# A change to a kernel

A Trainium2 kernel in raw Bass. Each change is traced through the code before it is run; then its result is given, and at the end why.

## The inputs

From the reference program:

~~~python
kernel_name = 'mk_gnn_preln_d4_gnn_r16_9e0f8b'
~~~

The reference program's inputs, by name, type and shape:

~~~text
x: float32 [6250, 96]
src: int32 [100000]
dst: int32 [100000]
L0_gnn_qW: float32 [96, 96]
L0_gnn_kW: float32 [96, 96]
L0_gnn_vW: float32 [96, 96]
L1_gnn_W: float32 [96, 96]
L1_gnn_b: float32 [96]
L3_gnn_W1: float32 [96, 96]
L3_gnn_b1: float32 [96]
L3_gnn_W2: float32 [96, 96]
L3_gnn_b2: float32 [96]
~~~

## The kernel

This version passes the check below. Parts that the changes do not touch are left out, as marked.

~~~python
from contextlib import ExitStack
import concourse.bass as bass
from concourse import mybir
ALU = mybir.AluOpType
ACT = mybir.ActivationFunctionType
AX = mybir.AxisListType
F32, F16, BF16, F8 = mybir.dt.float32, mybir.dt.float16, mybir.dt.bfloat16, mybir.dt.float8e4
I32, U16, U8 = mybir.dt.int32, mybir.dt.uint16, mybir.dt.uint8
P = 128
NODES, EDGES, D, HEADS = 6250, 100000, 96, 4
DH = D // HEADS
TILES = -(-NODES // P)
LAST = NODES - (TILES - 1) * P
GROUP = 2 * P
GROUPS = -(-NODES // GROUP)
# ... lines 16 to 18 left out
RUN = 36
TWOS_RUN = RUN // 2
EVEN = TILES // 4 * 4
NORMED = 4
CAP = P * RUN
SCAN = 125
COLS = EDGES // SCAN
STRIDE = 16
CHUNK = 5
CHUNKS = GROUPS // CHUNK
# ... lines 29 to 31 left out
EARLY = (CHUNKS - 1) * CHUNK
# ... lines 33 to 38 left out
BODIES = TILES // RING
# ... lines 40 to 48 left out
EPS_LN, EPS_ATT, EPS_MSG = 1e-5, 1e-8, 1e-7
STEPS, ALPHA, BETA = 10, 0.1, 0.9
THETA = BETA ** STEPS + ALPHA * sum(BETA ** i for i in range(STEPS))
class Sig:
    def __init__(self, k, name, start=0):
        self.sem = k.top.enter_context(k.nc.semaphore(name))
        self.base = start
# ... lines 56 to 58 left out
    def at(self, n):
        return self.base + n
class Again(Sig):
    def __init__(self, k, old, n):
        self.sem, self.base = old.sem, n
# ... lines 64 to 68 left out
    def at(self, X, e):
        return X * self.per + (e + 1 + self.base)
class Kernel:
    def __init__(self, nc, top):
        self.nc, self.top, self.sigs = nc, top, []
        self.v, self.a, self.pe, self.pool, self.sp = nc.vector, nc.scalar, nc.tensor, nc.gpsimd, nc.sync
    def sig(self, name, start=0):
        return Sig(self, name, start)
    def buf(self, ctx, name, shape, dt):
        return ctx.enter_context(self.nc.sbuf_tensor(name, shape, dt))
    def bank(self, ctx, name, dt=F32):
        return ctx.enter_context(self.nc.psum_tensor(name, [P, 2048 // mybir.dt.size(dt)], dt))
    def settle(self, eng):
        eng.sem_inc(self.spare.sem, 1)
# ... lines 83 to 88 left out
def tiles_of(b):
    return slice(b * RING, (b + 1) * RING)
def signals(k):
    k.spare = k.sig("spare")
# ... lines 93 to 101 stand in the diff
    k.bound_in = k.sig("bound_in")
    k.rows_t, k.rows_sb, k.kv_zero = (k.sig(x) for x in ("rows_t", "rows_sb", "kv_zero"))
    k.rows_out = [k.sig(f"rows_out{h}") for h in range(2)]
    k.prepared = k.sig("prepared")
    k.bt, k.val, k.counted, k.before, k.same, k.prod, k.ranked, k.rank, k.hot_r, k.placed, k.slots_out = (
        k.sig(x) for x in ("bt", "val", "counted", "before", "same", "prod", "ranked", "rank", "hot_r", "placed",
                           "slots_out"))
    k.codes, k.decoded, k.planes = k.sig("codes"), k.sig("decoded"), k.sig("planes")
    k.base1, k.full_s, k.full_ps, k.filled_s = (k.sig(x) for x in ("base1", "full_s", "full_ps", "filled_s"))
    attention_signals(k)
    k.most_s, k.most_ps, k.verdict = (k.sig(x) for x in ("most_s", "most_ps", "verdict"))
def constants_and_loads(k, x_in, dst_in, ws):
# ... lines 114 to 119 stand in the diff
        pool.iota(k.count1[:], [[1, P]], base=1, channel_multiplier=0,
                  allow_small_or_imprecise_dtypes=True).then_inc(k.const_raw.sem, 1)
        pool.wait_ge(k.const_raw.sem, k.const_raw.at(1))
        pool.affine_select(out=k.ident[:], in_=k.ident[:], compare_op=ALU.not_equal, fill=1.0, base=0,
                           pattern=[[-1, P]], channel_multiplier=1)
        pool.affine_select(out=k.tri[:], in_=k.ones[:], compare_op=ALU.is_gt, fill=0.0, base=0,
# ... lines 126 to 136 left out
    def scalar():
# ... lines 138 to 142 left out
        for b_, w, bias in zip(k.wl, (w1, w31, w32), (b1, b31, b32)):
            a.dma_start(b_[0:D, :], w).then_inc(k.params_in.sem, 16)
            a.dma_start(b_[D:D + 1, :], bias.rearrange("(a n) -> a n", a=1)).then_inc(k.params_in.sem, 16)
    gpsimd(), vector(), scalar(), sync()
def load_edges(k, src_in, dst_in):
    v, a, pe, pool, sp = k.v, k.a, k.pe, k.pool, k.sp
    with ExitStack() as ctx:
        below = k.buf(ctx, "below", [SCAN, GROUPS], F32)
# ... lines 151 to 166 stand in the diff
            some = k.dall[:].rearrange("p (e s) -> p e s", s=STRIDE)[:, :, 0]
            v.tensor_tensor(less[:], under(some, GROUPS), over(bound[:], COLS // STRIDE), ALU.is_lt).then_inc(k.below.sem, 1)
            v.wait_ge(k.below.sem, k.below.at(1))
            v.tensor_reduce(below[:], less[:], AX.X, ALU.add).then_inc(k.below.sem, 1)
            v.wait_ge(k.first_ps.sem, k.first_ps.at(1))
# ... lines 172 to 178 stand in the diff
                    norm.scale(turn - 2)
                if 1 <= turn <= NORMED:
                    norm.variance(turn - 1)
                if turn < NORMED:
                    norm.center(turn)
        def tensor():
            pe.wait_ge(k.consts.sem, k.consts.at(1))
# ... lines 186 to 192 stand in the diff
            for g in range(early):
                load(a, g, k.ed, dst_in)
            for turn in range(NORMED + 1):
                if turn >= 1:
                    norm.deviation(turn - 1)
                if turn < NORMED:
                    norm.square(turn)
                for g in range(early + a_turn * turn, min(early + a_turn * (turn + 1), GROUPS)):
                    load(a, g, k.ed, dst_in)
        def sync():
            sp.wait_ge(k.first.sem, k.first.at(2))
            for g in range(GROUPS):
# ... lines 205 to 216 stand in the diff
        self.mean, self.var, self.rstd = k.col
    def center(self, b):
        k, v, t = self.k, self.k.v, tiles_of(b)
        v.tensor_reduce(self.mean[:, t], k.X[:, t, :], AX.X, ALU.add).then_inc(k.ln_sum.sem, 1)
        v.wait_ge(k.ln_sum.sem, k.ln_sum.at(b + 1))
        v.tensor_scalar(self.mean[:, t], self.mean[:, t], 1.0 / D, None, ALU.mult).then_inc(k.ln_mean.sem, 1)
        v.wait_ge(k.ln_mean.sem, k.ln_mean.at(b + 1))
        v.tensor_tensor(k.H[:, t, :], k.X[:, t, :], over(self.mean[:, t], D), ALU.subtract).then_inc(k.ln_cen.sem, 1)
    def square(self, b):
        k, a, t = self.k, self.k.a, tiles_of(b)
        a.wait_ge(k.ln_cen.sem, k.ln_cen.at(b + 1))
        a.square(k.T[:, t, :], k.H[:, t, :]).then_inc(k.ln_sq.sem, 1)
    def variance(self, b):
# ... lines 230 to 241 stand in the diff
        v.reciprocal(self.rstd[:, t], self.rstd[:, t]).then_inc(k.ln_rstd.sem, 1)
        v.wait_ge(k.ln_rstd.sem, k.ln_rstd.at(b + 1))
        v.scalar_tensor_tensor(k.H[:, t, :], k.H[:, t, :], 0.0, over(self.rstd[:, t], D),
# ... lines 245 to 251 stand in the diff
    def __init__(self, k, spare):
        super().__init__(k)
        self.spare = spare
    def of(self, turn):
        b = NORMED + turn // self.STEPS
        return (b, turn % self.STEPS) if b < BODIES else (None, None)
    def columns(self, turn):
        k, v = self.k, self.k.v
        b, step = self.of(turn)
        if step == 1:
# ... lines 262 to 275 stand in the diff
        if step is None:
            return
        if step == 3:
            return self.deviation(b)
        tiles = range(RING * b, RING * b + RING)
        if step == 0:
            for t in tiles:
                x = a.activation(k.H[:, t, :], k.X[:, t, :], ACT.Copy, accum_out=self.mean[:, t:t + 1])
            x.then_inc(k.ln_sum.sem, 1)
        if step == 1:
            a.wait_ge(k.ln_mean.sem, k.ln_mean.at(b + 1))
            for t in tiles:
                x = a.activation(k.H[:, t, :], k.X[:, t, :], ACT.Identity, bias=self.mean[:, t:t + 1])
            x.then_inc(k.ln_cen.sem, 1)
        if step == 2:
# ... lines 291 to 297 stand in the diff
                x = a.activation(k.H[:, t, :], k.H[:, t, :], ACT.Relu, scale=self.rstd[:, t:t + 1])
# ... lines 299 to 305 stand in the diff
        for turn in range(BODIES + 2):
            if turn >= 2:
                norm.scale(turn - 2)
# ... lines 309 to 313 left out
        for turn in range(BODIES + 1):
# ... lines 315 to 320 left out
class Linear:
    def __init__(self, k, ctx, name, src, w, cols, bias, finish):
        self.k, self.src, self.w, self.cols, self.finish = k, src, w, cols, finish
        self.rows_in = D + 1 if bias else D
# ... lines 325 to 351 left out
    def outputs(self, i, eng):
        k = self.k
        for j in range(RING):
            t = RING * i + j
            eng.wait_ge(k.lin_mm.sem, k.lin_mm.at(t + 1))
# ... lines 357 to 361 left out
def linear(k, name, src, w, cols, bias, eng, finish):
    with ExitStack() as ctx:
        lin = Linear(k, ctx, name, src, w, cols, bias, finish)
# ... lines 365 to 370 left out
        def scalar_and_finish():
            for i in range(BODIES):
                lin.copies(i)
                if eng is k.a and i:
                    lin.outputs(i - 1, k.a)
            if eng is k.a:
# ... lines 377 to 381 left out
        if eng is k.v:
# ... lines 383 to 386 left out
class Folded:
# ... lines 388 to 425 left out
    def output(self, b, h):
        k, n = self.k, 2 * b + h
        j0, j1 = self.PARTS[h]
        eng, finish = self.finish[b // BODIES]
        eng.wait_ge(k.lin_mm.sem, k.lin_mm.at(n + 1))
# ... lines 431 to 444 left out
class Projection:
    PAIR = 2
    def __init__(self, k, ctx):
        self.k = k
        k.q2 = k.H[:].bitcast(F16)
# ... lines 450 to 455 left out
    def squares(self):
# ... lines 457 to 459 left out
        pe.matmul(self.turned[:, 0:3 * D], k.ones[0:D, :], self.w2[:], start=True, stop=True).then_inc(k.q_unit_ps.sem, 1)
    def roots(self):
# ... lines 462 to 468 left out
        a.sqrt(unit[:], unit[:]).then_inc(k.q_root.sem, 1)
    def units(self):
# ... lines 471 to 473 left out
        v.tensor_scalar(unit[:].bitcast(I32), unit[:].bitcast(I32), EXPONENT, None, ALU.bitwise_and).then_inc(k.q_unit.sem, 1)
# ... lines 475 to 490 left out
        pool.memset(k.kv[:, TILES:BTILES, :, :], 0.0).then_inc(k.kv_zero.sem, 1)
# ... lines 492 to 494 left out
    def transposes(self, g):
# ... lines 496 to 498 left out
        pe.wait_ge(k.ln_h.sem, k.ln_h.at(self.tiles(g)[-1] // RING + 1))
        for n, t in enumerate(self.tiles(g)):
            x = pe.transpose(self.turned[0:D, n * P:(n + 1) * P], k.H[:, t, :], k.ident[:])
# ... lines 502 to 521 left out
    def high(self, g):
        k, a = self.k, self.k.a
        a.wait_ge(k.lin_mm.sem, k.lin_mm.at(g + 1))
        a.wait_ge(k.x_plus.sem, k.x_plus.at(self.tiles(g)[-1] // RING + 1))
# ... lines 526 to 534 left out
    def end(self):
        k = self.k
        for e in (k.v, k.a, k.pe, k.pool, k.sp):
            e.wait_ge(k.q_lo.sem, k.q_lo.at(GROUPS))
            e.wait_ge(k.q_per.sem, k.q_per.at(5))
            e.wait_ge(k.kv_zero.sem, k.kv_zero.at(2))
        for s in (k.lin_tr, k.lin_copied, k.lin_mm):
            s.base += GROUPS
def load_slot_rows(k, tile, e):
    g0 = (e % CHUNKS) * CHUNK
    part, g0 = (0, g0) if g0 < EARLY else (1, g0 - EARLY)
# ... lines 546 to 548 left out
def bucket_edges(k, projection):
    v, a, pe, pool, sp = k.v, k.a, k.pe, k.pool, k.sp
    with ExitStack() as ctx:
        of_rows = k.rows[:].rearrange("p h c i e -> p (h c i e)")
        ti, valid, rel = (of_rows[:, 2 * i * GROUPS * RUN:2 * (i + 1) * GROUPS * RUN].bitcast(dt).rearrange(
            "p (g r) -> p g r", r=RUN) for i, dt in enumerate((I32, F32, F32)))
        base = k.buf(ctx, "base", [P, GROUPS], F32)
# ... lines 556 to 567 left out
        before = [k.buf(ctx, f"before{i}", [P, TILES, 2], BF16) for i in range(2)]
# ... lines 569 to 571 left out
        parts = ((0, EARLY), (EARLY, GROUPS))
        rows16 = [k.buf(ctx, f"rows16_{h}", [P, 2, BTILES, g1 - g0], F16) for h, (g0, g1) in enumerate(parts)]
        identh = k.buf(ctx, "identh", [P, P], F16)
        warm = k.buf(ctx, "warm", [P, 1], F32)
# ... lines 576 to 580 left out
        half_d, lower = (spare[:, (2 + i) * GROUPS * RUN:(3 + i) * GROUPS * RUN].bitcast(I32).rearrange(
# ... lines 582 to 590 left out
        norm = LateNorm(k, flat(k.ed[:])[:, 0:RING * D].bitcast(F32).rearrange("p (t d) -> p t d", d=D))
# ... lines 592 to 598 left out
        def vector():
            projection.squares()
            v.tensor_scalar(count0_2[:], over(k.count1[:], 2), 1.0, None, ALU.subtract)
# ... lines 602 to 607 stand in the diff
            v.tensor_scalar(half_d, k.ed[:], P, 8, ALU.bitwise_and, ALU.logical_shift_left)
            projection.roots()
            v.wait_ge(k.prepared.sem, k.prepared.at(1))
            v.tensor_scalar(valid, rel, float(GROUP - 1), None, ALU.is_le).then_inc(k.prepared.sem, 1)
# ... lines 612 to 619 left out
            v.scalar_tensor_tensor(lower, lower, float(FIRST_D * P), k.es[:], ALU.add, ALU.add).then_inc(k.prepared.sem, 1)
            v.wait_ge(k.prepared.sem, k.prepared.at(7))
            v.tensor_copy(tile_odd[:, :, 0:2 * RUN - 1], tile0[:, :, 1:2 * RUN]).then_inc(k.prepared.sem, 1)
            v.wait_ge(k.prepared.sem, k.prepared.at(8))
# ... lines 624 to 641 stand in the diff
            v.tensor_reduce(k.filled[:], pc[0:1, 0:2], AX.X, ALU.add).then_inc(k.filled_s.sem, 1)
        def decode(h):
            of = slice(*parts[h])
# ... lines 645 to 658 left out
        def planes(h):
            of = slice(*parts[h])
            bits = placed[:, :, of].bitcast(U16)
            v.wait_ge(k.decoded.sem, k.decoded.at(2 * h + 1))
            v.tensor_copy(k.slots[:, 0, :, of], rows16[h][:, 0, :, :]).then_inc(k.planes.sem, 1)
            v.tensor_scalar(k.slots[:, 2, :, of], second[:, :, of], 1.0, None, ALU.max).then_inc(k.planes.sem, 1)
            v.tensor_scalar(k.slots[:, 1, :, of], bits, 11, HIGH_D - 1, ALU.logical_shift_right,
                            ALU.bitwise_and).then_inc(k.planes.sem, 1)
            v.tensor_scalar(k.slots[:, 3, :, of], bits, 7, LOW_D - 1, ALU.logical_shift_right,
                            ALU.bitwise_and).then_inc(k.planes.sem, 1)
# ... lines 669 to 701 left out
                                count0_2[:].unsqueeze(1).to_broadcast([P, third // 2, P, 2]),
                                ranks[:, r0:r0 + third // 2, :, :], ALU.is_equal).then_inc(k.hot_r.sem, 1)
        def gpsimd():
# ... lines 705 to 712 stand in the diff
                    tensor_rank(turn - 1)
                if turn < GROUPS:
                    tensor_count(turn)
# ... lines 716 to 720 left out
                if turn > EARLY:
                    turn_early(turn - EARLY - 1)
# ... lines 723 to 727 left out
            pe.matmul(pc[0:1, 0:2], k.ones[:, 0:1], k.full[:], start=True, stop=True).then_inc(k.full_ps.sem, 1)
# ... lines 729 to 774 left out
        def scalar():
            for turn in range(GROUPS + 1):
# ... lines 777 to 782 left out
                if turn < GROUPS:
                    a.wait_ge(k.counted.sem, k.counted.at(turn + 1))
                    if turn >= 2:
                        a.wait_ge(k.prod.sem, k.prod.at(2 * (turn - 2) + 1))
# ... lines 787 to 792 stand in the diff
                if turn < GROUPS:
                    projection.high(turn)
                i = turn - EARLY - 1
                if 0 <= 8 * i < n_early:
# ... lines 797 to 803 stand in the diff
            of = k.slot_rows[0:m, h * n_early + n0:h * n_early + n1, :].rearrange("p (x i) e -> p i x e", i=2)
            for i in range(2):
                sp.dma_start(to[i][0:m, n0 // 2:n1 // 2, :], of[:, i, :, :]).then_inc(k.rows_out[h].sem, 16)
# ... lines 807 to 818 left out
        for e in (v, a, pe, pool, k.sp):
            e.wait_ge(k.rows_out[0].sem, k.rows_out[0].at(64))
            e.wait_ge(k.planes.sem, k.planes.at(8))
            e.wait_ge(k.filled_s.sem, k.filled_s.at(1))
def attention_signals(k):
# ... lines 824 to 833 left out
    k.added, k.added2 = k.sig("added"), k.sig("added2")
    k.row_out, k.col_out = ([Beat(k, f"at_{x}{b}", n) for b in range(2)] for x, n in (("row_out", 16 * CHUNKS + 16), ("col_out", 16)))
    k.out_c = Beat(k, "at_out_c", 2 * UP)
    k.av_set = k.sig("av_set")
def attention_and_adjacency(k, ctx):
# ... lines 839 to 858 left out
    bits = rowsum[:].bitcast(I32)
# ... lines 860 to 895 left out
    def sync_step(X, c, first=False, chunks=CP):
# ... lines 897 to 967 left out
    def vector_step(X, c, first=False, chunks=CP):
# ... lines 969 to 1010 left out
    def gpsimd_step(X, c, first=False, chunks=CP):
# ... lines 1012 to 1065 left out
    def tensor_step(X, c, first=False, chunks=CP):
# ... lines 1067 to 1082 left out
    def exponent(X, e):
# ... lines 1084 to 1086 left out
        a.activation(wv[i][:, :, D:D + HEADS], sc[i][:].rearrange("p (g h) -> p g h", h=HEADS), ACT.Exp,
                     scale=k.score_unit[:]).then_inc(k.exped.sem, 1)
# ... lines 1089 to 1110 left out
    def scalar_step(X, c, first=False, chunks=CP):
# ... lines 1112 to 1124 left out
    def paired(eng, step, lag=LAG, meanwhile=None):
        for c in range(lag):
            step(0, c, first=True)
        with eng.Fori(0, PAIRS - 1) as X:
            for c in range(lag, CP):
                step(X, c)
            for c in range(lag):
                step(X + 1, c)
        for c in range(lag, last_chunks + lag + 1):
            step(PAIRS - 1, c, chunks=last_chunks)
            if meanwhile and c == last_chunks + 1:
                meanwhile()
    def vector():
# ... lines 1138 to 1147 left out
        v.tensor_scalar(k.filled[:], k.filled[:], float(EDGES), None, ALU.is_equal).then_inc(k.most_s.sem, 1)
# ... lines 1149 to 1159 left out
        norm.scale(0)
    def first_norm():
        t = tiles_of(0)
# ... lines 1163 to 1166 left out
    def gpsimd():
        paired(pool, gpsimd_step)
        pool.wait_ge(k.normed.sem, k.normed.at(PAIRS - 1, last_tiles - 1))
        for b in range(1, BODIES):
            t = tiles_of(b)
            pool.tensor_tensor(k.X[:, t, :], k.X[:, t, :], k.R[:, t, :], ALU.add).then_inc(k.added2.sem, 1)
    def scalar():
        paired(a, scalar_step, meanwhile=lambda: norm.square(0))
        norm.deviation(0)
        a.wait_ge(k.ln_h.sem, k.ln_h.at(1))
        a.activation(k.T[:, tiles_of(0), :], k.H[:, tiles_of(0), :], ACT.Exp).then_inc(k.exps.sem, 1)
    norm = Norm(k)
# ... lines 1179 to 1184 left out
def verdict(k):
    v, pe = k.v, k.pe
    with ExitStack() as ctx:
# ... lines 1188 to 1199 left out
        return k.nc.values_load(fits[0:1, 0:1], min_val=0, max_val=1)
def dense_signals(k):
    k.ring_in = [k.sig(f"ring{r}") for r in range(RING)]
    k.used, k.free, k.done = k.sig("used", RING - 1), k.sig("free", RING), k.sig("done", RING)
    k.w2_set, k.unit_root, k.shrunk = (k.sig(x) for x in ("w2_set", "unit_root", "shrunk"))
    k.u_set, k.exps, k.prods, k.hi, k.res, k.lo, k.hi2, k.res2, k.lo2 = (
        k.sig(x) for x in ("u_set", "exps", "prods", "hi", "res", "lo", "hi2", "res2", "lo2"))
    k.low, k.sums, k.den_ok, k.inv, k.msg = (k.sig(x) for x in ("low", "sums", "den_ok", "inv", "msg"))
    k.agg = k.sig("agg", 1)
    k.deg0, k.deg_sqrt, k.deg_rec, k.deg_end = (k.sig(x) for x in ("deg0", "deg_sqrt", "deg_rec", "deg_end"))
    k.begun, k.part = k.sig("begun"), k.sig("part")
    k.z_sum, k.uf, k.u_hi, k.u_res, k.u_ready = (k.sig(x) for x in ("z_sum", "uf", "u_hi", "u_res", "u_ready"))
    k.ended, k.scaled = k.sig("ended"), k.sig("scaled")
    k.unit, k.unit_ps, k.per_unit = (k.sig(x) for x in ("unit", "unit_ps", "per_unit"))
    k.x_out = k.sig("x_out")
def edge_signals(k):
    k.e_all, k.e_in, k.e_ix, k.e_row = (k.sig(x) for x in ("e_all", "e_in", "e_ix", "e_row"))
    k.e_rel, k.e_hot = k.sig("e_rel", 1), k.sig("e_hot", 1)
    k.e_sum, k.e_acc = k.sig("e_sum", 1), k.sig("e_acc", 1)
# ... lines 1219 to 1221 left out
class Blocks:
# ... lines 1223 to 1261 left out
    def sync(self, ended=None, early=0):
        n = len(self.U) * BODIES
        for i in range(n):
            self.loads(i, 0 if i else early)
# ... lines 1266 to 1278 left out
def softmax_dense(k, ps, bank, Y, Ua):
    v, a, pe = k.v, k.a, k.pe
    with ExitStack() as ctx:
# ... lines 1282 to 1287 left out
        norm = Norm(k)
# ... lines 1289 to 1293 left out
        def vector():
# ... lines 1295 to 1310 left out
            for i in range(BODIES):
                v.wait_ge(k.agg.sem, k.agg.at(i))
                tiles = tiles_of(i)
                for h, (j0, j1) in enumerate(Folded.PARTS):
# ... lines 1315 to 1322 left out
                    den, num, eps, inverse = (x[:, j0:j1] for x in (dn[:, :, 0, :], dn[:, :, 1, :], e[:], inv[:]))
# ... lines 1324 to 1332 left out
                    v.tensor_tensor(num, num, eps, ALU.add).then_inc(k.msg.sem, 1)
# ... lines 1334 to 1356 left out
        def remainders(b):
            t = tiles_of(b)
# ... lines 1359 to 1362 left out
        def scalar():
            for b in range(BODIES):
                t = tiles_of(b)
                if b:
                    a.wait_ge(k.ln_h.sem, k.ln_h.at(b + 1))
                    a.activation(k.T[:, t, :], k.H[:, t, :], ACT.Exp).then_inc(k.exps.sem, 1)
# ... lines 1369 to 1375 left out
                a.activation(U[:, t, D:2 * D], k.T[:, t, :], ACT.Copy, scale=LO)
                a.wait_ge(k.res2.sem, k.res2.at(b + 1))
                a.activation(U[:, t, 3 * D:4 * D], Y[:, t, :], ACT.Copy, scale=LO).then_inc(k.lo2.sem, 1)
# ... lines 1379 to 1383 left out
        def scalar_sums():
            for i in range(BODIES):
                for j in range(RING):
                    a.wait_ge(k.free.sem, k.free.at(RING * i + j + 1 - RING))
                    a.wait_ge(k.done.sem, k.done.at(RING * i + j + 1))
                    a.activation(lo[:, j, :, :], halves(ps[j])[:, :, 1, :], ACT.Copy, scale=1.0 / LO).then_inc(k.low.sem, 1)
                tiles = tiles_of(i)
                a.wait_ge(k.deg0.sem, k.deg0.at(i + 1))
                a.sqrt(k.rc[:, tiles], k.rc[:, tiles]).then_inc(k.deg_sqrt.sem, 1)
# ... lines 1393 to 1399 left out
                a.activation(Ua[:, tiles, D:2 * D], k.T[:, tiles, :], ACT.Copy, scale=LO).then_inc(k.u_ready.sem, RING)
# ... lines 1401 to 1434 left out
        scalar(), vector(), scalar_sums(), tensor(), blocks.sync(early=1), first_loads()
# ... lines 1436 to 1444 left out
def degree_columns(k, unit, rc_is_there=False):
    v, a = k.v, k.a
    columns = (k.g, k.dinv) if rc_is_there else (k.g, k.dinv, k.rc)
    def vector():
# ... lines 1449 to 1452 left out
        for n, t in enumerate(columns):
            v.wait_ge(k.deg_sqrt.sem, k.deg_sqrt.at(n + 1))
            v.reciprocal(t[:], t[:]).then_inc(k.deg_rec.sem, 1)
        v.wait_ge(k.deg_rec.sem, k.deg_rec.at(len(columns)))
# ... lines 1457 to 1462 left out
    def scalar():
        for n, t in enumerate(columns):
            a.wait_ge(k.deg0.sem, k.deg0.at(n + 1))
            a.sqrt(t[:], t[:]).then_inc(k.deg_sqrt.sem, 1)
# ... lines 1467 to 1469 left out
def relu_to_h(k):
    return lambda t, ps: k.a.activation(k.H[:, t, :], ps, ACT.Relu)
def relu_add_to_x(k):
    return lambda t, ps: k.v.scalar_tensor_tensor(k.X[:, t, :], ps, 0.0, k.X[:, t, :], ALU.max, ALU.add)
def begin(k, b):
    v, t = k.v, tiles_of(b)
    v.wait_ge(k.ln_h.sem, k.ln_h.at(b + 1))
    v.scalar_tensor_tensor(k.T[:, t, :], k.H[:, t, :], SCALE, over(k.rc[:, t], D), ALU.mult, ALU.mult).then_inc(k.begun.sem, 1)
    v.wait_ge(k.begun.sem, k.begun.at(b + 1))
    v.tensor_scalar(k.H[:, t, :], k.T[:, t, :], ALPHA, None, ALU.mult).then_inc(k.part.sem, 1)
def end_appnp(k, b):
    v, t = k.v, tiles_of(b)
    v.tensor_tensor(k.T[:, t, :], k.T[:, t, :], over(k.out[:, t], D), ALU.mult).then_inc(k.ended.sem, 1)
    v.wait_ge(k.ended.sem, k.ended.at(b + 1))
    v.tensor_tensor(k.X[:, t, :], k.X[:, t, :], k.T[:, t, :], ALU.add).then_inc(k.ln_x.sem, 1)
    v.wait_ge(k.ln_x.sem, k.ln_x.at(b + 1))
class Unit:
# ... lines 1487 to 1494 left out
    def sums(self):
        k, pe = self.k, self.k.pe
        pe.wait_ge(k.w2_set.sem, k.w2_set.at(1))
        pe.matmul(self.bank[:, 0:D], k.ones[0:D + 1, :], self.w2[:], start=True, stop=True).then_inc(k.unit_ps.sem, 1)
# ... lines 1499 to 1502 left out
    def root(self):
        k, a = self.k, self.k.a
        a.wait_ge(k.unit.sem, k.unit.at(1))
        a.sqrt(self.unit[:], self.unit[:]).then_inc(k.unit_root.sem, 1)
    def power(self):
        k, v, unit = self.k, self.k.v, self.unit
        v.wait_ge(k.unit_root.sem, k.unit_root.at(1))
        v.tensor_scalar(unit[:].bitcast(I32), unit[:].bitcast(I32), EXPONENT, None, ALU.bitwise_and).then_inc(k.unit.sem, 1)
# ... lines 1511 to 1514 left out
def appnp_and_convolutions(k, ctx, ps, bank, Ua, out):
# ... lines 1516 to 1523 left out
    norm = Norm(k)
    last = STEPS - 1
# ... lines 1526 to 1528 left out
            sp.wait_ge(k.done.sem, k.done.at(RING * n["at"] + r + 1 - RING))
            k.settle(sp)
            sp.dma_start(k.ring[r][:, 0:WIDE], k.t_d[RING * n["body"] + r, :, :]).then_inc(k.ring_in[r].sem, 16)
    def products(n):
        for r in range(RING):
            pe.wait_ge(k.free.sem, k.free.at(RING * n["at"] + r + 1 - RING))
            pe.wait_ge(k.ring_in[r].sem, k.ring_in[r].at(16 * n["at"] + 16))
            k.settle(pe)
            w = k.ring[r][:, 0:WIDE].bitcast(F8).rearrange("p (g e h) -> p g e h", e=P, h=2)
            for t in range(TILES):
                if r == 0 and t == TILES - RING:
                    pe.wait_ge(k.u_ready.sem, k.u_ready.at(TILES * n["step"] + TILES))
# ... lines 1541 to 1544 left out
    def rows(n):
        for j in range(RING):
# ... lines 1547 to 1552 left out
            v.scalar_tensor_tensor(uf[j][:], z[:, j, :], k.g[:, tile], flat(k.H[:, tile, :]), ALU.mult,
# ... lines 1554 to 1557 left out
    def copies(n):
        for j in range(RING):
# ... lines 1560 to 1563 left out
            a.activation(lo[:, j, :], ps[j][:, D:2 * D], ACT.Copy, scale=1.0 / LO).then_inc(k.low.sem, 1)
# ... lines 1565 to 1569 left out
            a.activation(flat(n["next"][:, tile, D:2 * D]), res[j][:], ACT.Copy, scale=LO).then_inc(k.u_ready.sem, 1)
    def numbers(eng):
        def bodies(step, U, Un, first=0):
            if eng is pe:
                pe.wait_ge(k.u_ready.sem, k.u_ready.at(TILES * step + TILES - RING))
                k.settle(pe)
            with eng.Fori(first, BODIES) as i:
                yield {"step": step, "body": i, "at": step * BODIES + i, "this": U, "next": Un}
        yield from bodies(0, Ua, Ub, 1 if eng in (pe, sp) else 0)
        with eng.Fori(0, last // 2) as s:
            yield from bodies(2 * s + 1, Ub, Ua)
            yield from bodies(2 * s + 2, Ua, Ub)
    def last_numbers():
        return [{"step": last, "body": b, "at": last * BODIES + b, "this": Ub} for b in range(BODIES)]
# ... lines 1584 to 1589 left out
    def last_rows():
        for n in last_numbers():
            b = n["body"]
            t = tiles_of(b)
            for j in range(RING):
# ... lines 1595 to 1598 left out
                v.scalar_tensor_tensor(k.T[:, RING * b + j, :], z[:, j, :], k.g[:, RING * b + j:RING * b + j + 1],
                                       k.H[:, RING * b + j, :], ALU.mult, ALU.add).then_inc(k.uf.sem, 1)
            v.wait_ge(k.uf.sem, k.uf.at(RING * n["at"] + RING))
# ... lines 1602 to 1604 left out
            norm.scale(b)
            v.wait_ge(k.ln_h.sem, k.ln_h.at(b + 1))
            v.scalar_tensor_tensor(UD[:, t, :], k.H[:, t, :], SCALE, over(k.dinv[:, t], D), ALU.mult,
# ... lines 1608 to 1616 left out
    def last_copies():
        for n in last_numbers():
            b = n["body"]
            t = tiles_of(b)
            for j in range(RING):
# ... lines 1622 to 1624 left out
                a.activation(lo[:, j, :], ps[j][:, D:2 * D], ACT.Copy, scale=1.0 / LO).then_inc(k.low.sem, 1)
# ... lines 1626 to 1630 left out
            a.activation(Ua[:, t, D:2 * D], k.T[:, t, :], ACT.Copy, scale=LO).then_inc(k.lo.sem, 1)
# ... lines 1632 to 1644 left out
    of_all = STEPS * BODIES
# ... lines 1646 to 1650 left out
    folded = Folded(k, bank, k.T, k.wl[1:3], k.agg, [
        (a, lambda t, sums: a.activation(k.H[:, t, :], sums, ACT.Relu)),
# ... lines 1653 to 1667 left out
    def vector():
        for i in range(both):
            b, t, second = i % BODIES, tiles_of(i % BODIES), i >= BODIES
# ... lines 1671 to 1688 left out
            else:
                v.wait_ge(k.lin_out.sem, k.lin_out.at(2 * i + 2))
                v.tensor_tensor(UD[:, t, :], k.H[:, t, :], over(k.dinv[:, t], D), ALU.mult).then_inc(k.scaled.sem, 1)
# ... lines 1692 to 1696 left out
    def scalar():
        for i in range(both):
            b, t = i % BODIES, tiles_of(i % BODIES)
            for j in range(RING):
                a.wait_ge(k.free.sem, k.free.at(RING * i + j + 1 - RING))
                a.wait_ge(k.done.sem, k.done.at(RING * i + j + 1))
                a.activation(lo[:, j, :], ps[j][:, D:2 * D], ACT.Copy, scale=1.0 / LO).then_inc(k.low.sem, 1)
# ... lines 1704 to 1707 left out
            if i < BODIES:
# ... lines 1709 to 1711 left out
                a.activation(Ub[:, t, D:2 * D], k.T[:, t, :], ACT.Copy, scale=LO).then_inc(k.lo2.sem, 1)
# ... lines 1713 to 1743 left out
class Edges:
    def __init__(self, k, ctx, src_in, dst_in):
        self.k = k
        self.src = k.buf(ctx, "e_src", [SCAN, COLS], I32)
        self.dst = k.buf(ctx, "e_dst", [SCAN, COLS], I32)
        self.ix = k.buf(ctx, "e_ixb", [SCAN, 2], I32)
# ... lines 1750 to 1777 left out
    def sum(self, loads, key, width, attend=False):
# ... lines 1779 to 1804 left out
        def vector():
            v.memset(self.acc[:, :, 0:width], 0.0).then_inc(k.e_zero.sem, 1)
            v.wait_ge(k.e_zero.sem, k.e_zero.at(1))
            with v.Fori(0, COLS) as e:
# ... lines 1809 to 1816 left out
                with v.Fori(0, TILES) as b:
# ... lines 1818 to 1822 left out
                    v.tensor_scalar(self.rel[:], self.rel[:], float(P), None, ALU.subtract).then_inc(k.e_rel.sem, 1)
# ... lines 1824 to 1828 left out
        def scalar():
            with a.Fori(0, COLS) as e:
                a.wait_ge(k.e_clip.sem, k.e_clip.at(e + 1))
                a.activation(self.msg[:, D:D + HEADS], self.sc[:], ACT.Exp).then_inc(k.e_exp.sem, 1)
# ... lines 1833 to 1848 left out
                       (k.e_acc, TILES)):
            s.base += per * COLS
        for e in (v, a, pe, pool, k.sp):
# ... lines 1852 to 1858 stand in the diff
    q_d = k.nc.dram_tensor("e_qkv", [TILES * P, 3 * D], F32).ap()
    v.memset(k.X[:, TILES - 1, :], 0.0).then_inc(k.x_zero.sem, 1)
# ... lines 1861 to 1867 left out
    v.wait_ge(k.ln_h.sem, k.ln_h.at(0))
    v.tensor_tensor(k.X[:], k.X[:], k.H[:], ALU.add).then_inc(k.x_plus.sem, 1)
    for e in (v, a, k.pe):
        e.wait_ge(k.x_plus.sem, k.x_plus.at(BODIES + 1))
    with ExitStack() as ctx:
        qkv = k.buf(ctx, "e_allb", [P, TILES, 3 * D], F32)
        linear(k, "e_qkv_lin", k.H, k.wq, 3 * D, False, a, lambda t, ps: a.activation(qkv[:, t, :], ps, ACT.Copy))
# ... lines 1875 to 1878 left out
    with ExitStack() as ctx:
        E = Edges(k, ctx, src_in, dst_in)
        wide = E.wide
        def step(ins, n=1):
# ... lines 1883 to 1887 left out
        step(v.tensor_scalar(den, E.acc[:, :, D:D + HEADS], EPS_ATT, None, ALU.add))
        step(v.reciprocal(den, den))
        for h in range(HEADS):
            step(v.tensor_tensor(k.T[:, :, h * DH:(h + 1) * DH], E.acc[:, :, h * DH:(h + 1) * DH],
                                 den[:, :, h:h + 1].to_broadcast([P, TILES, DH]), ALU.mult))
        v.tensor_copy(k.odeg[:, 0:TILES], E.acc[:, :, AV - 1])
        step(v.tensor_tensor(k.X[:], k.X[:], k.T, ALU.add))
        layernorm(k)
        a.wait_ge(k.ln_h.sem, k.ln_h.at(0))
        a.activation(wide[:, :, 0:D], k.H[:], ACT.Exp).then_inc(k.exps.sem, 1)
        k.exps.base += 1
        v.wait_ge(k.exps.sem, k.exps.at(0))
        v.tensor_tensor(wide[:, :, D:2 * D], k.H[:], wide[:, :, 0:D], ALU.mult)
# ... lines 1901 to 1906 left out
        step(v.tensor_scalar(m, den, 0.5, None, ALU.max))
        step(v.reciprocal(m, m))
        step(v.tensor_tensor(m, m, num, ALU.mult))
        step(v.tensor_tensor(m, m, e, ALU.add))
        v.tensor_tensor(k.T, m, k.H[:], ALU.add)
        step(v.tensor_copy(k.ideg[:], E.acc[:, :, 2 * D]))
# ... lines 1913 to 1923 left out
        for s in range(STEPS):
            E.publish(E.u_d, k.T)
            E.sum([(E.u_d, E.dst, E.msg[:, 0:D])], E.src, D)
            step(v.tensor_tensor(k.T, E.acc[:, :, 0:D], over(k.g[:], D), ALU.mult))
            v.tensor_tensor(k.T, k.T, k.H[:], ALU.add).then_inc(k.e_rows.sem, 1)
# ... lines 1929 to 1933 left out
        k.ln_x.base += BODIES
        layernorm(k)
        v.wait_ge(k.ln_h.sem, k.ln_h.at(0))
        for name, w, eng, finish in (("e_l3a", k.wl[1], a, relu_to_h), ("e_l3b", k.wl[2], v, relu_add_to_x)):
            v.tensor_tensor(k.T, k.H[:], over(k.dinv[:], D), ALU.mult).then_inc(k.e_rows.sem, 1)
            E.publish(E.u_d, k.T)
            E.sum([(E.u_d, E.src, E.msg[:, 0:D])], E.dst, D)
            step(v.tensor_tensor(k.T, k.T, E.acc[:, :, 0:D], ALU.add))
            step(v.tensor_tensor(k.T, k.T, over(k.dinv[:], D), ALU.mult))
            for x in (k.pe, a):
                x.wait_ge(k.e_rows.sem, k.e_rows.at(0))
            linear(k, name, k.T, w, D, True, eng, finish(k))
    store_x(k, out)
def gnn(nc, x_in, src_in, dst_in, qw, kw, vw, w1, b1, w31, b31, w32, b32, out):
    with ExitStack() as top:
        k = Kernel(nc, top)
# ... lines 1950 to 1953 left out
        k.rows_d = [nc.dram_tensor(f"slot_rows_d{h}", [-(-BTILES // TURN[h]) * TURN[h], n, 2, P], F16).ap()
                    for h, n in enumerate((EARLY, CHUNK))]
        k.c_d = nc.dram_tensor("adjacency", [BTILES, P, WIDE], U8).ap()
        k.t_d = nc.dram_tensor("adjacency_t", [BTILES, P, WIDE], U8).ap()
        k.X = k.buf(top, "X", [P, TILES, D], F32)
        k.H = k.buf(top, "H", [P, TILES, D], F32)
        k.R = k.buf(top, "T", [P, BTILES, D], F32)
        k.T = k.R[:, 0:TILES, :]
        k.ident = k.buf(top, "ident", [P, P], F32)
        k.identb = k.buf(top, "identb", [P, P], BF16)
        k.count1 = k.buf(top, "count1", [P, P], BF16)
        k.pid = k.buf(top, "pid", [P, 2], F32)
# ... lines 1966 to 1971 stand in the diff
        k.most = k.buf(top, "most_all", [P, 1], F32)
        k.full = k.buf(top, "full", [P, 2], F32)
        k.fits = k.buf(top, "fits", [1, 1], I32)
        k.filled = k.buf(top, "filled", [1, 1], F32)
        k.col = [k.buf(top, f"col{i}", [P, TILES], F32) for i in range(3)]
        k.aT = [k.buf(top, f"aT{i}", [P, RING * P], F32) for i in range(2)]
        k.wq = k.buf(top, "wq", [D, 3 * D], F32)
        k.wl = [k.buf(top, f"wl{i}", [D + 1, D], F32) for i in range(3)]
        with ExitStack() as ctx:
# ... lines 1981 to 1985 left out
            k.v_unit = k.buf(ctx, "v_unit", [P, 1], F32)
            k.bound = k.buf(ctx, "bound", [P, 2], F32)
# ... lines 1988 to 1993 stand in the diff
                for e in (v, a, pe, pool, sp):
                    e.wait_ge(k.params_in.sem, k.params_in.at(16 * 9))
# ... lines 1996 to 1999 left out
        k.rc, k.out, k.g, k.dinv, k.dinv_out = (
            k.buf(top, x, [P, TILES], F32) for x in ("col_rc", "col_out", "col_g", "col_dinv", "col_dinv_out"))
        before = [s.base for s in k.sigs]
        with nc.If(dense > 0):
            dense_layers(k, out)
        for s, base in zip(k.sigs, before):
# ... lines 2006 to 2026 left out
~~~

## The check

Each version is built for the chip and then run in the instruction-level simulator with its race detector on. The run must end, and the outputs must be finite and agree with the reference within bounds. A version can fail by a data race, a semaphore race, a deadlock, NaN or inf, wrong values, a read of memory that it has not written, or a refusal by the build. The simulator fills memory that was never written with NaN and refuses most reads of bytes that still belong to an earlier tile. The race detector takes semaphore waits and drains, with what follows from them, as order. Queue order serves between TensorE's matmuls and transposes, except in the row-tile case below; on another engine it does not order a compute instruction's write after an earlier compute instruction's read, whatever the distance. It also counts as data races, when nothing orders them, two engines on one PSUM bank and 32-partition quadrant, reads included; two matmuls from different row tiles of one tiling mode into one bank and quadrant; and two Pool instructions in which different Q7 cores both read or both write the same 16 partitions, the cores being counted from each operand's start partition. A wait on an engine's compute instruction covers its earlier compute instructions. Most reads of SBUF or PSUM bytes last written under another tensor's name are refused, padding included.

## Change 1, to the kernel above

~~~diff
--- before.py
+++ after.py
@@ -93,9 +93,8 @@
     k.const_raw, k.consts, k.ident_b = k.sig("const_raw"), k.sig("consts"), k.sig("ident_b")
     k.x_zero, k.dall_in, k.x_in, k.params_in = (k.sig(x) for x in ("x_zero", "dall_in", "x_in", "params_in"))
     k.below, k.first_ps, k.first, k.edges_in = (k.sig(x) for x in ("below", "first_ps", "first", "edges_in"))
-    k.ln_x, k.ln_sum, k.ln_mean, k.ln_cen, k.ln_sq, k.ln_var, k.ln_vare, k.ln_std, k.ln_rstd, k.ln_h = (
-        k.sig(x) for x in ("ln_x", "ln_sum", "ln_mean", "ln_cen", "ln_sq", "ln_var", "ln_vare", "ln_std", "ln_rstd",
-                           "ln_h"))
+    k.ln_x, k.ln_sum, k.ln_mean, k.ln_cen, k.ln_sq, k.ln_var, k.ln_std, k.ln_rstd, k.ln_h = (
+        k.sig(x) for x in ("ln_x", "ln_sum", "ln_mean", "ln_cen", "ln_sq", "ln_var", "ln_std", "ln_rstd", "ln_h"))
     k.lin_tr, k.lin_copied, k.lin_mm, k.lin_out = (k.sig(x) for x in ("lin_tr", "lin_copied", "lin_mm", "lin_out"))
     k.x_plus, k.q_unit, k.q_unit_ps, k.q_root, k.q_scaled, k.q_per, k.q_hi, k.q_lo = (
         k.sig(x) for x in ("x_plus", "q_unit", "q_unit_ps", "q_root", "q_scaled", "q_per", "q_hi", "q_lo"))
@@ -114,6 +113,7 @@
     v, a, pool, sp = k.v, k.a, k.pool, k.sp
     def gpsimd():
         pool.memset(k.ones[:], 1.0)
+        pool.memset(k.eps[:], EPS_LN)
         pool.memset(k.ident[:], 0.0)
         pool.iota(k.pid[:], [[P, 2]], base=1, channel_multiplier=1, allow_small_or_imprecise_dtypes=True)
         pool.iota(k.dpid[:], [[P, 2]], base=FIRST_D, channel_multiplier=1, allow_small_or_imprecise_dtypes=True)
@@ -151,16 +151,17 @@
         bound = k.buf(ctx, "below_bound", [SCAN, GROUPS], F32)
         less = k.buf(ctx, "less", [SCAN, GROUPS, COLS // STRIDE], BF16)
         first_f = k.buf(ctx, "first_fb", [1, GROUPS], F32)
-        first = k.buf(ctx, "first", [1, GROUPS], I32)
         pc = k.bank(ctx, "pc")
         norm = Norm(k)
-        early = 4
-        a_turn = 5
+        early = 5
+        a_turn = 4
         def gpsimd():
             pool.iota(bound[:], [[GROUP, GROUPS]], base=0, channel_multiplier=0,
                       allow_small_or_imprecise_dtypes=True).then_inc(k.bound_in.sem, 1)
             for b in range(NORMED):
-                add_h(k, b)
+                pool.wait_ge(k.ln_h.sem, k.ln_h.at(b + 1))
+                t = tiles_of(b)
+                pool.tensor_tensor(k.X[:, t, :], k.X[:, t, :], k.H[:, t, :], ALU.add).then_inc(k.x_plus.sem, 1)
         def vector():
             v.wait_ge(k.dall_in.sem, k.dall_in.at(16))
             v.wait_ge(k.bound_in.sem, k.bound_in.at(1))
@@ -172,7 +173,7 @@
             v.tensor_scalar(first_f[:], pc[0:1, 0:GROUPS], float(STRIDE), float(EDGES - CAP + STRIDE), ALU.mult,
                             ALU.min).then_inc(k.first.sem, 1)
             v.wait_ge(k.first.sem, k.first.at(1))
-            v.tensor_scalar(first[:], first_f[:], -float(STRIDE), 0.0, ALU.add, ALU.max).then_inc(k.first.sem, 1)
+            v.tensor_scalar(k.first_edge[:], first_f[:], -float(STRIDE), 0.0, ALU.add, ALU.max).then_inc(k.first.sem, 1)
             v.wait_ge(k.x_in.sem, k.x_in.at(32))
             for turn in range(NORMED + 2):
                 if turn >= 2:
@@ -186,7 +187,7 @@
             pe.wait_ge(k.below.sem, k.below.at(2))
             pe.matmul(pc[0:1, 0:GROUPS], k.ones[0:SCAN, 0:1], below[:], start=True, stop=True).then_inc(k.first_ps.sem, 1)
         def load(eng, g, buf_, arr):
-            at = eng.value_load(first[0:1, g:g + 1], min_val=0, max_val=EDGES - CAP)
+            at = eng.value_load(k.first_edge[0:1, g:g + 1], min_val=0, max_val=EDGES - CAP)
             eng.dma_start(buf_[:, g, :], arr[bass.ds(at, CAP)].rearrange("(p r) -> p r", p=P)).then_inc(k.edges_in.sem, 16)
         def scalar():
             a.wait_ge(k.first.sem, k.first.at(2))
@@ -205,12 +206,7 @@
                 load(sp, g, k.es, src_in)
         gpsimd(), vector(), tensor(), scalar(), sync()
         for e in (v, a, pe, pool, sp):
-            e.wait_ge(k.edges_in.sem, k.edges_in.at(32 * GROUPS))
             e.wait_ge(k.ln_h.sem, k.ln_h.at(NORMED))
-def add_h(k, b):
-    k.pool.wait_ge(k.ln_h.sem, k.ln_h.at(b + 1))
-    t = tiles_of(b)
-    k.pool.tensor_tensor(k.X[:, t, :], k.X[:, t, :], k.H[:, t, :], ALU.add).then_inc(k.x_plus.sem, 1)
 class Norm:
     def __init__(self, k):
         self.k = k
@@ -230,12 +226,10 @@
         k, v, t = self.k, self.k.v, tiles_of(b)
         v.wait_ge(k.ln_sq.sem, k.ln_sq.at(b + 1))
         v.tensor_reduce(self.var[:, t], k.T[:, t, :], AX.X, ALU.add).then_inc(k.ln_var.sem, 1)
-        v.wait_ge(k.ln_var.sem, k.ln_var.at(b + 1))
-        v.tensor_scalar(self.var[:, t], self.var[:, t], 1.0 / D, EPS_LN, ALU.mult, ALU.add).then_inc(k.ln_vare.sem, 1)
     def deviation(self, b):
         k, a, t = self.k, self.k.a, tiles_of(b)
-        a.wait_ge(k.ln_vare.sem, k.ln_vare.at(b + 1))
-        a.sqrt(self.rstd[:, t], self.var[:, t]).then_inc(k.ln_std.sem, 1)
+        a.wait_ge(k.ln_var.sem, k.ln_var.at(b + 1))
+        a.activation(self.rstd[:, t], self.var[:, t], ACT.Sqrt, bias=k.eps[:], scale=1.0 / D).then_inc(k.ln_std.sem, 1)
     def scale(self, b):
         k, v, t = self.k, self.k.v, tiles_of(b)
         v.wait_ge(k.ln_std.sem, k.ln_std.at(b + 1))
@@ -245,7 +239,7 @@
                                ALU.max, ALU.mult).then_inc(k.ln_h.sem, 1)
     def end(self):
         k = self.k
-        for s in (k.ln_sum, k.ln_mean, k.ln_cen, k.ln_sq, k.ln_var, k.ln_vare, k.ln_std, k.ln_rstd, k.ln_h):
+        for s in (k.ln_sum, k.ln_mean, k.ln_cen, k.ln_sq, k.ln_var, k.ln_std, k.ln_rstd, k.ln_h):
             s.base += BODIES
 class LateNorm(Norm):
     STEPS = 5
@@ -262,14 +256,15 @@
             t = tiles_of(b)
             v.wait_ge(k.ln_sum.sem, k.ln_sum.at(b + 1))
             v.tensor_scalar(self.mean[:, t], self.mean[:, t], -1.0 / D, None, ALU.mult).then_inc(k.ln_mean.sem, 1)
-        if step == 3:
-            t = tiles_of(b)
-            v.wait_ge(k.ln_sq.sem, k.ln_sq.at(b + 1))
-            v.tensor_scalar(self.var[:, t], self.var[:, t], 1.0 / D, EPS_LN, ALU.mult, ALU.add).then_inc(k.ln_vare.sem, 1)
         if step == 4:
             t = tiles_of(b)
             v.wait_ge(k.ln_std.sem, k.ln_std.at(b + 1))
             v.reciprocal(self.rstd[:, t], self.rstd[:, t]).then_inc(k.ln_rstd.sem, 1)
+        if turn % self.STEPS == 0 and NORMED <= NORMED + turn // self.STEPS - 1 < BODIES:
+            b = NORMED + turn // self.STEPS - 1
+            t = tiles_of(b)
+            v.wait_ge(k.ln_h.sem, k.ln_h.at(b + 1))
+            v.tensor_tensor(k.X[:, t, :], k.X[:, t, :], k.H[:, t, :], ALU.add).then_inc(k.x_plus.sem, 1)
     def rows(self, turn):
         k, a = self.k, self.k.a
         b, step = self.of(turn)
@@ -291,7 +286,7 @@
             a.wait_ge(k.ln_cen.sem, k.ln_cen.at(b + 1))
             for t in tiles:
                 x = a.activation(self.spare[:, t % RING, :], k.H[:, t, :], ACT.Square, accum_out=self.var[:, t:t + 1])
-            x.then_inc(k.ln_sq.sem, 1)
+            x.then_inc(k.ln_var.sem, 1)
         if step == 4:
             a.wait_ge(k.ln_rstd.sem, k.ln_rstd.at(b + 1))
             for t in tiles:
@@ -299,7 +294,7 @@
             x.then_inc(k.ln_h.sem, 1)
     def end(self):
         super().end()
-        self.k.ln_var.base -= BODIES - NORMED
+        self.k.ln_sq.base -= BODIES - NORMED
 def layernorm(k):
     norm = Norm(k)
     def vector():
@@ -602,6 +597,7 @@
             v.tensor_copy(number_2[:], over(k.count1[:, 0:TILES], 2))
             v.tensor_copy(identh[:], k.ident[:])
             v.memset(placed[:, TILES:BTILES, :], 0.0)
+            v.wait_ge(k.edges_in.sem, k.edges_in.at(32 * GROUPS))
             v.wait_ge(k.base1.sem, k.base1.at(2))
             v.tensor_tensor(rel, k.ed[:], over(base[:], RUN), ALU.subtract).then_inc(k.prepared.sem, 1)
             v.tensor_scalar(ti, k.es[:], 7, None, ALU.logical_shift_right).then_inc(k.prepared.sem, 1)
@@ -624,18 +620,18 @@
             v.tensor_tensor(code[:], lower, half_d, ALU.add).then_inc(k.prepared.sem, 1)
             v.wait_ge(k.prepared.sem, k.prepared.at(10))
             for turn in range(GROUPS + 1):
-                norm.columns(turn)
                 if turn:
                     vector_before(turn - 1)
+                norm.columns(turn)
                 if turn < GROUPS:
                     vector_count(turn)
                 if turn:
                     projection.low(turn - 1)
+                    if turn == GROUPS:
+                        planes(0)
                     vector_place(turn - 1)
                 if turn == EARLY + 1:
                     decode(0)
-                if turn == EARLY + 2:
-                    planes(0)
             decode(1)
             planes(1)
             v.wait_ge(k.full_ps.sem, k.full_ps.at(1))
@@ -705,8 +701,6 @@
             pool.iota(base[:], [[GROUP, GROUPS]], base=0, channel_multiplier=0,
                       allow_small_or_imprecise_dtypes=True).then_inc(k.base1.sem, 1)
             pool.memset(tile0, 0.0).then_inc(k.base1.sem, 1)
-            for b in range(NORMED, BODIES):
-                add_h(k, b)
         def tensor():
             for turn in range(GROUPS + 1):
                 if turn:
@@ -787,6 +781,8 @@
                     a.activation(before[turn % 2][:], over(pp[turn % 2][:, 0:TILES], 2), ACT.Copy).then_inc(k.before.sem, 1)
                     projection.copy(turn)
                     norm.rows(turn)
+                if turn == EARLY:
+                    a.activation(warm[:], k.ones[:, 0:1], ACT.Exp).then_inc(k.kv_zero.sem, 1)
                 if turn:
                     a.wait_ge(k.placed.sem, k.placed.at(g + 1))
                     a.activation(placed[:, 0:TILES, g:g + 1], po[:, 0:TILES].unsqueeze(2), ACT.Copy).then_inc(k.slots_out.sem, 1)
@@ -797,7 +793,6 @@
                     n1 = min(8 * i + 8, n_early)
                     copy_rows(0, 8 * i, n1, EARLY * min(TURN[0], BTILES - 4 * i * TURN[0]))
             copy_rows(1, 0, 4, CHUNK * TURN[1])
-            a.activation(warm[:], k.ones[:, 0:1], ACT.Exp).then_inc(k.kv_zero.sem, 1)
         def spread(h, n0, n1):
             to = k.rows_d[h].rearrange("(x t) g i e -> i (t g) x e", t=TURN[h])
             m = min(TURN[h], BTILES - n0 // 2 * TURN[h]) * (parts[h][1] - parts[h][0])
@@ -1852,7 +1847,7 @@
             e.wait_ge(k.e_acc.sem, k.e_acc.at(0))
 def general_layers(k, x_in, src_in, dst_in, out):
     v, a, sp = k.v, k.a, k.sp
-    for s in (k.ln_sum, k.ln_mean, k.ln_cen, k.ln_sq, k.ln_var, k.ln_vare, k.ln_std, k.ln_rstd, k.ln_h):
+    for s in (k.ln_sum, k.ln_mean, k.ln_cen, k.ln_sq, k.ln_var, k.ln_std, k.ln_rstd, k.ln_h):
         s.base += 1
     for e in (v, sp):
         e.wait_ge(k.added2.sem, k.added2.at(BODIES - 1))
@@ -1966,6 +1961,7 @@
         k.dpid = k.buf(top, "dpid", [P, 2], F32)
         k.tri = k.buf(top, "tri", [P, P], BF16)
         k.ones = k.buf(top, "ones", [P, P], F32)
+        k.eps = k.buf(top, "eps", [P, 1], F32)
         k.odeg = k.buf(top, "odeg", [P, BTILES], F32)
         k.ideg = k.buf(top, "ideg", [P, TILES], F32)
         k.ring = [k.buf(top, "ring_0", [P, SLOT], U8)]
@@ -1988,6 +1984,7 @@
             with ExitStack() as c2:
                 k.es = k.buf(c2, "es", [P, GROUPS, RUN], I32)
                 k.ed = k.buf(c2, "ed", [P, GROUPS, RUN], I32)
+                k.first_edge = k.buf(c2, "first", [1, GROUPS], I32)
                 k.dall = k.buf(c2, "dall", [SCAN, COLS], I32)
                 constants_and_loads(k, x_in, dst_in, (qw, kw, vw, w1, b1, w31, b31, w32, b32))
                 load_edges(k, src_in, dst_in)
~~~

### Trace

**Step 1. The diff, in order.**
- `signals`: `ln_vare` is dropped, which frees one semaphore.
- Constants: a Pool memset of the new `k.eps`.
- `load_edges`: `first` becomes `k.first_edge`. `early`/`a_turn` go from 4/5 to 5/4. `add_h` is inlined for 4 bodies. The exit wait on `edges_in` goes, for five engines.
- `Norm`: `variance` only sums, and `deviation` is a Sqrt with scale and bias. `end` loses `ln_vare`.
- `LateNorm`: the step 3 column work goes. The X add for bodies 4 to 6 moves to Vector. Squares increment `ln_var`. `end` corrects `ln_sq`.
- `bucket_edges`: Vector waits for `edges_in`. `columns` and `planes(0)` move. Pool loses its adds. `warm` moves to turn 20.
- `general_layers` drops one name. `gnn` adds two buffers.

**Step 2. Constants.** TILES = 49 and GROUPS = 25. EARLY = 20, and CHUNKS = 5. The printed uses fit RING = 7 and BODIES = 7.

**Step 3. Is `k.eps` written before the first Sqrt reads it?** The memset precedes the `count1` iota that increments `const_raw`. Pool waits on that value, and `consts` follows in unprinted lines. Tensor waits for `consts.at(1)`, its matmul increments `first_ps`, Vector waits for that and increments `first`, and Scalar begins with `a.wait_ge(k.first.sem, k.first.at(2))`. The same `consts` count guards `k.ones`, whose memset stands one line before the `eps` memset. The bias is [P, 1] F32 in SBUF. The Trainium skill's page "ScalarE: Activation LUTs" gives `func(scale * in + bias)` with a per-partition bias pointer, so the operand is legal.

**Step 4. Is the value the same?** It was sqrt(sum/D + eps) in two instructions and is now sqrt((1/D)·sum + eps) in one. In `LateNorm`, `accum_out` leaves the raw sum in `self.var`, and the removed step 3 scaling is supplied by the inherited `deviation`. No scaling is done twice.

**Step 5. Loads.** Scalar loads g = 0..4, then turns 0..4 load 5–8, 9–12, 13–16, 17–20 and 21–24. That is 25, and SP issues 25 more. 50·16 = 800 = 32·25, so `edges_in.at(32 * GROUPS)` is reachable and needs every increment.

**Step 6. What leaves with the exit wait?** Every engine could formerly assume that `es` and `ed` had landed.
- Vector: the first printed readers, `rel` and `ti`, stand just after the new wait. The earlier `number_2`, `identh` and `placed` lines do not read them.
- Scalar writes the head of `ed` through `self.spare` at turn 2. At turn 0 it has waited for `counted.at(1)`, which rests on `vector_count(0)`, behind the `edges_in` wait. `half_d` reads `ed`, and `lower` reads `es`, before the Vector loop too.
- Pool writes `base` and `tile0`. `tile0` is ready by `base1.at(2)`, before `es` and `ed` are read, so it cannot sit over them in a working kernel.

**Step 7. Do buffers die under a late load?** SP or Scalar may still run `value_load` after the inner context closes. `k.first_edge` is in `c2` with `es` and `ed`, so it stays allocated. After `c2`, a reuse follows `planes.at(8)`, which lies after Vector's wait for all 50 DMAs, each issued after its own `value_load`. `below`, `less`, `bound`, `first_f` and `pc` are last read by Tensor or Vector ahead of Vector's `ln_h` increments, and `ln_h.at(NORMED)` remains for all five engines.

**Step 8. Late norm by hand.** Body 4:
- Turn 0: Scalar step 0, `ln_sum`.
- Turn 1: Vector `ln_mean`, Scalar `ln_cen`.
- Turn 2: Scalar squares, `ln_var` = 5.
- Turn 3: Scalar `deviation(4)` waits for `ln_var.at(5)`, its own increment.
- Turn 4: Vector reciprocal, Scalar Relu, `ln_h` = 5.
- Turn 5: 4 + 1 − 1 = 4, so Vector waits for `ln_h.at(5)` and adds.

Bodies 5 and 6 are added at turns 10 and 15. Turn 0 gives 3 and is excluded, and turns 20 and 25 give 7 and 8, excluded by `< BODIES`.

**Step 9. Can the swapped order deadlock?** `columns(t)` waits only for results of Scalar's `rows(t-1)`. In Scalar's iteration t−1 that precedes the `placed` wait, and needs `counted.at(t)`, done in Vector's iteration t−1. `vector_before(t-1)` needs Scalar's `before` copy, also ahead of `rows(t-1)`. In the other direction, `rows(t)` stands after `counted.at(t + 1)`, and `columns(t)` still precedes `vector_count(t)`. No cycle appears; the body of `vector_before` is unprinted.

**Step 10. Is `x_plus` a semaphore race, now with two engines?** Pool makes 1..4, Vector 5..7. Pool's fourth add precedes its `base1` increments, and Vector has waited for `base1.at(2)` before its loop, so 4 comes before 5. `high(13)` has tile 27 and needs 4; `high(14)` has tile 29 and needs 5, made at turn 5; `high(17)` needs 6, and `high(24)` needs 7. The general path's `BODIES + 1` still counts 7 plus one.

**Step 11. Hazards of the Vector add.** Scalar read X of body 4 at turns 0 and 1, before its `ln_h`. Tensor only reads H. The overwrite of H as `q2` waits for `x_plus`. Afterwards all engines wait for `q_lo.at(GROUPS)`; `projection.low` runs on Vector after the adds, so later Pool work on X is ordered.

**Step 12. Bases.** `ln_var` now counts 4 + 3 = 7 and takes +7. `ln_sq` counts only 4 and takes 7 − 3 = 4. Attention's `square(0)` makes `ln_sq` 5 and its variance makes `ln_var` 8, each equal to `at(1)`. Vector's `ln_var` 4 precedes Scalar's 5, because Scalar waited for `at(4)` in `deviation(3)`. Every printed `ln_vare` mention is gone.

**Step 13. T and `var` reuse.** Scalar's `ln_var` wait covers Vector's reduce of T and its write of `var`. `scale` still waits for `ln_std` before the reciprocal.

**Step 14. `planes(0)`.** It now runs at turn 25, after `decode(0)` at turn 21 and before `decode(1)`. Its `decoded.at(1)` is met. It reads columns 0–19 of `placed`, while Scalar writes columns 20–24. The only printed wait on `planes` is the final `at(8)`, and 4 + 4 are made. Tensor's unprinted lines decide whether another exists.

**Step 15. `warm`.** Turn 20 occurs once, so `kv_zero` still totals 2 with Pool's memset. Any `at(1)` wait would be in unprinted lines. Square roots end at turn 13. The write to `warm` precedes Scalar's `slots_out` 21..25, which the second half's decoding and thus `planes.at(8)` rest on, so the buffer's reuse is covered.

**Step 16. Space.** Growth is one [P, 1] column plus a 100-byte row that outlives its old context. The total cannot be formed from the printed lines.

**Step 17. Weighing.** No fault follows from the printed lines. The riskiest new access is Vector's read of `ed` while loads may be in flight, closed by `v.wait_ge(k.edges_in.sem, k.edges_in.at(32 * GROUPS))`. Next is the two-engine `x_plus`, closed by `base1.at(2)`. The version is expected to pass; what risk remains lies in unprinted readers of `ed`, `planes` or `kv_zero`.

Verdict before the run: it passes the check (chance of passing: 84 in 100).

### Result

The version passed the check.

## Why change 1 passed

A near version deadlocked:

~~~text
DeadlockException: Deadlock detected!
simulate(): machine quiescent with 53 timeline(s) still parked — deadlock:
  core 0 I-1607: parked on SemWait { wait: SyncWait { sync_type: semaphore, id: 140, ant_name: Some("bt"), wait_mode: sem_ge_imm, wait_value: Some(2), wait_reg: None }, receive_overhead_ns: 29 }
~~~

From that version to this one:

~~~diff
--- before.py
+++ after.py
@@ -781,7 +781,7 @@
                     a.activation(before[turn % 2][:], over(pp[turn % 2][:, 0:TILES], 2), ACT.Copy).then_inc(k.before.sem, 1)
                     projection.copy(turn)
+                    norm.rows(turn)
                 if turn == EARLY:
                     a.activation(warm[:], k.ones[:, 0:1], ACT.Exp).then_inc(k.kv_zero.sem, 1)
-                    norm.rows(turn)
                 if turn:
                     a.wait_ge(k.placed.sem, k.placed.at(g + 1))
~~~

The place most easily broken is the Scalar loop of `bucket_edges`, where the change inserts `if turn == EARLY:` directly below `norm.rows(turn)`. The late norm works only if that call runs on each of turns 0 to 14, as it does under `if turn < GROUPS:`. Body 4 then gets its `ln_sum` at turn 0, its centring at turn 1, squares at 2, root at 3 and `ln_h` at 4. Vector's `columns(1)` waits for `ln_sum.at(5)`, made one Scalar turn earlier, and the X add at turn 5 waits for `ln_h.at(5)`.

In the near version the call stands inside `if turn == EARLY:`, so it runs once, at turn 20. There `of(20)` gives b = 4 + 4 = 8, not below 7, so `rows` returns at once. No late `ln_sum` is ever made. Vector has run `vector_before(0)` and parks in `columns(1)`, ahead of `vector_count(1)`. The message names a wait for `bt` to reach 2. That fits a second count never issued, but the lines that increment `bt` are left out, so this link is likely only. The rule comes from the code: a wait needs an increment that is executed.

On a chip. No chip run of this version is shown, and a pass in the simulator leaves that open.

The trace in hindsight. The forecast was right. Steps 8 and 9 decided it: they place `rows(t-1)` before each `columns(t)` and find no cycle. Step 10 adds that `high(14)` needs the fifth `x_plus`, made at turn 5. Step 2 inferred RING and BODIES. Steps 3, 6, 9, 14 and 15 leaned on left-out lines: how `consts` is made, where `tile0` lies, the body of `vector_before`, other waits on `planes`, and any `kv_zero.at(1)` wait. Step 16 left the space total open. The pass settles these for the check: the build found room, and no left-out reader raced or hung.

To carry over. When a one-time block is inserted beside a per-turn call in one engine's loop, check which `if` encloses the call, and run the other engine's first waiting turn against the increments actually executed.
